# A change to a kernel

A Trainium2 kernel in raw Bass. Each change is traced through the code before it is run; then its result is given, and at the end why.

## The inputs

From the reference program:

~~~python
kernel_name = 'mk_conv_seq_d4_conv_nhwc256_ffa9a0'
~~~

The reference program's inputs, by name, type and shape:

~~~text
x: float32 [2, 64, 64, 256]
L0_conv_Wq: float32 [256, 256]
L0_conv_Wk: float32 [256, 256]
L0_conv_Wv1: float32 [256, 256]
L0_conv_Wv2: float32 [256, 256]
L0_conv_Wo: float32 [256, 256]
L0_conv_ln_agg_g: float32 [256]
L0_conv_ln_agg_b: float32 [256]
L0_conv_W1: float32 [256, 512]
L0_conv_b1: float32 [512]
L0_conv_W2: float32 [512, 256]
L0_conv_b2: float32 [256]
L0_conv_ln_out_g: float32 [256]
L0_conv_ln_out_b: float32 [256]
L1_conv_ln_gamma: float32 [256]
L1_conv_ln_beta: float32 [256]
L1_conv_w_q: float32 [256, 256]
L1_conv_b_q: float32 [256]
L1_conv_w_k: float32 [256, 256]
L1_conv_b_k: float32 [256]
L1_conv_w_v: float32 [256, 256]
L1_conv_b_v: float32 [256]
L1_conv_w_p: float32 [256, 256]
L1_conv_b_p: float32 [256]
L2_conv_Wq: float32 [256, 256]
L2_conv_Wk: float32 [256, 256]
L2_conv_Wv1: float32 [256, 256]
L2_conv_Wv2: float32 [256, 256]
L2_conv_Wo: float32 [256, 256]
L2_conv_ln_agg_g: float32 [256]
L2_conv_ln_agg_b: float32 [256]
L2_conv_W1: float32 [256, 512]
L2_conv_b1: float32 [512]
L2_conv_W2: float32 [512, 256]
L2_conv_b2: float32 [256]
L2_conv_ln_out_g: float32 [256]
L2_conv_ln_out_b: float32 [256]
L3_conv_kernel: float32 [3, 3, 256]
~~~

## The kernel

This version passes the check below. Parts that the changes do not touch are left out, as marked.

~~~python
from contextlib import ExitStack
import numpy as np
import concourse.bass as bass
from concourse import mybir
F32 = mybir.dt.float32
F32R = mybir.dt.float32r
ALU = mybir.AluOpType
ACT = mybir.ActivationFunctionType
AX_X = mybir.AxisListType.X
AX_XY = mybir.AxisListType.XY
P = 128
B, N, E, H = 2, 64, 256, 8
D = E // H
# ... lines 14 to 16 left out
R = P // D
# ... lines 18 to 26 left out
TOK = N * N
# ... lines 28 to 45 left out
CREDIT = 96
def after(step, per=1, nth=None):
    return step.number * per + (per if nth is None else nth) + CREDIT
def slot_after(step, dmas=1):
    return (step.pair + 1) * (16 * dmas) + CREDIT
def credit(nc, sems):
    with nc.Block() as block:
        @block.gpsimd
        def _(pool):
            for sem in sems:
                pool.sem_inc(sem, CREDIT)
# ... lines 57 to 59 left out
        def _(pool):
            for sem in sems:
                pool.sem_clear(sem)
def settle(eng, sem):
    eng.sem_inc(sem, 1)
def inverse_root(eng, lib, variance, root, to, tmp, sem, step):
    lib.reciprocal(to, root).then_inc(sem, 1)
    eng.wait_ge(sem, after(step, 5, 1))
    lib.tensor_tensor(tmp, to, to, ALU.mult).then_inc(sem, 1)
    eng.wait_ge(sem, after(step, 5, 2))
    lib.tensor_tensor(tmp, tmp, variance, ALU.mult).then_inc(sem, 1)
    eng.wait_ge(sem, after(step, 5, 3))
    lib.tensor_scalar(tmp, tmp, -0.5, 1.5, ALU.mult, ALU.add).then_inc(sem, 1)
    eng.wait_ge(sem, after(step, 5, 4))
    lib.tensor_tensor(to, to, tmp, ALU.mult).then_inc(sem, 1)
    eng.wait_ge(sem, after(step, 5))
def high_part(lib, to, of):
    return lib.tensor_copy(to, of)
def triangle_layer(nc, consts, x, w, out, name):
    with ExitStack() as ctx:
# ... lines 80 to 83 left out
        psum = ctx.enter_context(nc.psum_tensor(f"{name}_psum", [P, 8, BANK], F32))
# ... lines 85 to 91 left out
        scores = sb("scores", [P, R * N, N])
        scores_i = scores[:, :, :].rearrange("p (r i) l -> p r i l", r=R)
        neg_max = sb("neg_max", [P, R * N])[:, :]
        neg_max_i = neg_max.rearrange("p (r i) -> p r i", r=R)
        work = sb("work", [P, 15744])
        at = [0]
        def part(n):
            at[0] += n
            assert at[0] <= 15744
            return work[:, at[0] - n:at[0]]
        x_row = [part(2 * E).rearrange("p (t c) -> p t c", t=2) for _ in range(2)]
        x_col = [part(2 * E).rearrange("p (t c) -> p t c", t=2) for _ in range(2)]
# ... lines 104 to 112 stand in the diff
        v1_diag = part(E * 32)
        prod_d = [part(CU * N) for _ in range(2)]
        prod_p = [part(CU * N) for _ in range(2)]
        a_sb = [part(HPOOL * N) for _ in range(2)]
        probs = part(2 * R * N)
        x_pair, x_res, x_pairT, hn, hT, on = (part(E) for _ in range(6))
        o_sb = part(REGIONS * P).rearrange("p (k i j) -> p k i j", k=REGIONS, i=2)
        reluT = part(F)
# ... lines 121 to 131 left out
        with nc.Block() as block:
            @block.sync
            def _(sp):
                for dst, src in ((wv1, w["Wv1"]), (w1, w["W1"]), (w2, w["W2"])):
                    sp.dma_start(dst[:, :, :], src.rearrange("(k p) n -> p k n", p=P)).then_inc(weights_in, 16)
                wo_rows = w["Wo"].rearrange("(k q g) n -> g q k n", k=REGIONS, g=4)
                for g in range(4):
                    for i in range(2):
                        rows = slice(32 * g + 16 * i, 32 * g + 16 * i + 16)
                        sp.dma_start(wo[rows, :, :], wo_rows[g]).then_inc(weights_in, 16)
                for dst, src in ((agg_g, w["ln_agg_g"]), (agg_b, w["ln_agg_b"]), (b1, w["b1"]), (b2, w["b2"])):
                    sp.dma_start(dst[:, :], src.rearrange("(k p) -> p k", p=P), allow_slow_non_contiguous=True).then_inc(weights_in, 16)
                for dst, src in ((out_g, w["ln_out_g"]), (out_b, w["ln_out_b"])):
                    sp.dma_start(dst[:, :], src.rearrange("(a n) -> a n", a=1).to_broadcast([P, E])).then_inc(weights_in, 16)
            @block.tensor
            def _(pe):
                pe.wait_ge(weights_in, 16 * WEIGHTS)
                for f in range(FC):
                    for k in range(KC):
                        mm = nc.tensor.matmul(psum[:, 0, f:f + 1], w1[:, k, f * P:f * P + P], b2[:, k:k + 1],
                                              start=(k == 0), stop=(k == KC - 1))
                mm.then_inc(b1_mm, 1)
            @block.vector
            def _(dve):
                for i in range(2):
                    ins = nc.vector.tensor_reduce(row_mask[:, i:i + 1],
                                                  eye.rearrange("p (g i q) -> p i g q", g=4, i=2)[:, i], AX_XY, ALU.add)
                ins.then_inc(mask_made, 1)
                dve.wait_ge(b1_mm, 1)
                nc.vector.tensor_tensor(b1[:, :], b1[:, :], psum[:, 0, 0:FC], ALU.subtract).then_inc(b1_made, 1)
                nc.vector.tensor_tensor(agg_b[:, :], agg_b[:, :], b2[:, :], ALU.add).then_inc(b_made, 1)
# ... lines 163 to 170 stand in the diff
                 "probs_ready", "a_mm", "a_copy", "d_ready", "p_ready", "unit_mm",
                 "o_copy", "wo_mm", "h0_ready", "stats1", "mean1", "stats2",
                 "mean2", "root", "rstd", "hn_ready", "hT_mm", "hT_copy", "w1_mm",
                 "relu_ready", "w2_mm", "on_ready", "scaled", "out_ready", "out_stored",
                 "settled", "sp_settled")
        s = {k: sem(k) for k in names}
        credit(nc, s.values())
        rows_in, cols_in = (s["rows_in0"], s["rows_in1"]), (s["cols_in0"], s["cols_in1"])
        with nc.Fori(0, B) as b:
            def group_steps(eng, body):
                half = b * (GROUPS // 2)
                body(Step(half, -1), None)
                for g in range(2):
                    body(Step(half, g), (0, g))
                with eng.Fori(0, GROUPS // 2 - 2) as i:
                    for u in range(2):
                        body(Step(half + i, 2 + u), (i, 2 + u))
                for g in (GROUPS - 2, GROUPS - 1):
                    body(Step(half, g), (0, g))
# ... lines 190 to 196 stand in the diff
                        sp.wait_ge(s["xT_mm"], after(g - 2))
                        for t in range(2):
                            sp.dma_start(x_row[g.slot][:, t, :],
                                         x_toks[bass.ds(b, 1), bass.ds(i * 2 + t, 1)].rearrange("a s p c -> p (a s c)")
                                         ).then_inc(rows_in[g.slot], 16)
                            for j in range(2):
                                sp.dma_start(x_col[g.slot][N * j:N * j + N, t, :],
                                             x_cols[bass.ds(b, 1), bass.ds(i * 2 + t, 1), j].rearrange("a s r c -> r (a s c)")
                                             ).then_inc(cols_in[g.slot], 16)
                    half = b * (GROUPS // 2)
                    load(Step(half, 0), 0)
                    for dst, src in ((wq, w["Wq"]), (wk, w["Wk"]), (wv2, w["Wv2"])):
                        sp.dma_start(dst, src.rearrange("(k p) n -> p k n", p=P)).then_inc(s["qkv_in"], 16)
                    load(Step(half, 1), 1)
                    with sp.Fori(0, GROUPS // 2 - 1) as i:
                        for u in range(2):
# ... lines 213 to 221 stand in the diff
                        nxt = g + 1
                        if where is None or g.odd < GROUPS - 1:
                            pe.wait_ge(rows_in[nxt.slot], slot_after(nxt, 2))
                            pe.wait_ge(cols_in[nxt.slot], slot_after(nxt, 4))
                            pe.wait_ge(s["rowT_copy"], after(nxt - 1))
                            pe.wait_ge(s["colT_copy"], after(nxt - 1))
                            for bank, src in ((t_bank[0], x_row[nxt.slot]), (t_bank[1], x_col[nxt.slot])):
                                for k in range(KC):
                                    for t in range(2):
                                        c = (k * 2 + t) * P
# ... lines 232 to 238 stand in the diff
                                                          wv2[:, k, :], start=(k == 0), stop=(k == KC - 1))
                            mm.then_inc(s["v2_mm"], 1)
                        if where is None or g.odd < GROUPS - 1:
                            if where is None:
                                pe.wait_ge(s["qkv_in"], (b + 1) * 48 + CREDIT)
# ... lines 244 to 251 stand in the diff
                                    for k in range(KC):
                                        mm = nc.tensor.matmul(psum[:, bank, t * 2 * P:(t + 1) * 2 * P],
                                                              wt[:, k, t * P:t * P + P], src[:, k],
                                                              start=(k == 0), stop=(k == KC - 1))
# ... lines 256 to 270 stand in the diff
                def _(act):
                    def body(g, where):
                        nxt = g + 1
                        if where is None or g.odd < GROUPS - 1:
                            act.wait_ge(s["xT_mm"], after(nxt))
                            act.wait_ge(s["qk_mm"], after(nxt - 1))
                            nc.scalar.activation(rowT[:, :, :], psum[:, t_bank[0], :].rearrange("p (k n) -> p k n", k=KC),
                                                 ACT.Copy).then_inc(s["rowT_copy"], 1)
                        if where is not None:
                            i, u = where
                            act.wait_ge(s["v2_mm"], after(g))
                            for odd in range(2):
                                of = v2_psum[N * odd:N * odd + N, :, :]
                                for twice in range(2):
                                    rows = slice(N * twice, N * twice + N)
                                    to = v2[rows, :, bass.ds((i * 2 + u) * 4, 4)].rearrange("p n (a b) -> p b n a", b=2)[:, odd]
                                    ins = nc.scalar.activation(to, of.rearrange("p a n -> p n a"), ACT.Copy)
                            ins.then_inc(s["v2_copy"], 1)
                        if where is None or g.odd < GROUPS - 1:
                            act.wait_ge(s["qk_mm"], after(nxt))
                            act.wait_ge(s["scores_mm"], after(nxt - 2))
# ... lines 292 to 312 stand in the diff
                    def body(g, where):
                        nxt = g + 1
                        if where is None or g.odd < GROUPS - 1:
                            dve.wait_ge(s["xT_mm"], after(nxt))
                            dve.wait_ge(s["v2_mm"], after(nxt - 2))
                            nc.vector.tensor_copy(colT[nxt.slot], psum[:, t_bank[1], :].rearrange("p (k n) -> p k n", k=KC)
                                                  ).then_inc(s["colT_copy"], 1)
                        if where is not None and where[1] > 0:
# ... lines 321 to 335 stand in the diff
                        nc.vector.tensor_reduce(group_max, scores[:, :, bass.ds((i * 2 + u) * 4, 4)], AX_X, ALU.max
                                                ).then_inc(s["group_max"], 1)
                        dve.wait_ge(s["group_max"], after(g))
                        nc.vector.tensor_tensor(neg_max, neg_max, group_max, ALU.max).then_inc(s["maxima"], 1)
                    def after_maxima(g):
                        return g.number + 2 * b + 2 + CREDIT
                    nc.vector.memset(neg_max, float(np.finfo(np.float32).min)).then_inc(s["maxima"], 1)
                    group_steps(dve, body)
# ... lines 344 to 346 left out
                    nc.vector.tensor_scalar(neg_max, neg_max, -1.0 / float(np.sqrt(D)), None, ALU.mult
# ... lines 348 to 351 left out
            ND, NPL = len(ORDINAL["D"]), len(ORDINAL["P"])
            LOW = P
            LAST_LOW = ORDINAL["D"][LOW // CU - 1]
            A, OW, T, V, Y, X, Z = (0, 1), 2, 3, 4, 5, 6, 7
# ... lines 356 to 360 left out
            def first_channel(u):
                e = UNITS[u]
                return (0 if e == "D" else HD * D) + ORDINAL[e].index(u) * CU
            def pair_steps(eng, body):
# ... lines 365 to 370 left out
                with eng.Fori(0, HALF - 2) as i:
# ... lines 372 to 375 left out
            def single_steps(eng, body):
# ... lines 377 to 382 left out
                with eng.Fori(2, PAIRS - 2) as n:
# ... lines 384 to 386 left out
            def after_root(n, nth=5, per=5):
                return (n.number + b - 1) * per + nth + CREDIT
# ... lines 389 to 395 left out
            with nc.Block() as block:
                @block.sync
                def _(sp):
                    def load_pair(m, i):
                        sp.wait_ge(s["pairT_mm"], after(m - 1))
                        sp.dma_start(x_pair, x_toks[bass.ds(b, 1), bass.ds(i, 1)].rearrange("a s p c -> p (a s c)")
                                     ).then_inc(s["pair_in"], 16)
                    def load_res(m, i):
                        sp.wait_ge(s["h0_ready"], after(m - 1))
                        sp.dma_start(x_res, x_toks[bass.ds(b, 1), bass.ds(i, 1)].rearrange("a s p c -> p (a s c)")
                                     ).then_inc(s["res_in"], 16)
                    def store(m, i):
                        sp.wait_ge(s["out_ready"], after(m))
                        sp.dma_start(out_toks[bass.ds(b, 1), bass.ds(i, 1)].rearrange("a s p c -> p (a s c)"),
# ... lines 410 to 428 left out
                def _(pe):
                    def unit(n, u):
                        if UNITS[u] == "D":
                            k = ORDINAL["D"].index(u)
# ... lines 433 to 451 left out
                    def body(n, prep, units, dense, last, i):
# ... lines 453 to 488 left out
                        if prep:
                            pe.wait_ge(s["probs_ready"], after(nxt))
                            a_bank = psum[:, T, :].rearrange("p (t r j) -> p t r j", t=2, r=R)
                            for r in range(R):
# ... lines 493 to 520 left out
                def _(act):
                    def body(n, prep, units, dense, last, i):
                        nxt, prv, old = n + 1, n - 1, n - 2
                        if last:
                            act.wait_ge(s["w1_mm"], after(old))
                            act.wait_ge(s["w2_mm"], after(old - 1))
                            for f in range(FC):
                                ins = nc.scalar.activation(reluT[:, f * P:f * P + P], psum[:, Z, f * P:f * P + P],
                                                           ACT.Relu, bias=b1[:, f:f + 1])
                            ins.then_inc(s["relu_ready"], 1)
                        if prep:
                            act.wait_ge(s["a_copy"], after(nxt - 1))
                            for c in range(2 * R):
                                r, ii = divmod(c, 2)
                                ins = nc.scalar.activation(
                                    psum[:, T, c * N:c * N + N],
                                    scores_i[:, r, bass.ds((i + 1) * 2 + ii, 1), :].rearrange("p a l -> p (a l)"),
                                    ACT.Exp, bias=neg_max_i[:, r, bass.ds((i + 1) * 2 + ii, 1)], scale=1.0 / float(np.sqrt(D)),
                                    accum_out=sums[nxt.slot][:, c:c + 1])
                            ins.then_inc(s["exp_ready"], 1)
# ... lines 541 to 546 left out
                        if prep:
                            act.wait_ge(s["pairT_mm"], after(nxt))
                            act.wait_ge(s["v1_mm"], after(nxt - 1))
                            nc.scalar.activation(x_pairT, psum[:, V, 0:E], ACT.Copy).then_inc(s["pairT_copy"], 1)
# ... lines 551 to 555 left out
                        if prep:
# ... lines 557 to 559 left out
                            nc.scalar.activation(a_sb[nxt.slot], psum[:, T, HD * N:H * N], ACT.Copy)
                            nc.scalar.activation(psum[:, A[nxt.slot], 0:HD * N], psum[:, T, 0:HD * N], ACT.Copy
# ... lines 562 to 567 left out
                        if dense:
                            act.wait_ge(s["hT_mm"], after(prv))
                            act.wait_ge(s["w2_mm"], after(prv - 1))
                            for k in range(KC):
                                ins = nc.scalar.activation(hT[:, k * P:k * P + P], psum[:, Y, k * P:k * P + P], ACT.Identity,
                                                           bias=agg_b[:, k:k + 1], scale=agg_g[:, k:k + 1])
                            ins.then_inc(s["hT_copy"], 1)
                        if prep:
                            act.wait_ge(s["v1_mm"], after(nxt))
                            act.wait_ge(s["v1_diag_zero"], b + 1 + CREDIT)
                            act.wait_ge(s["unit_mm"], after(nxt - 1, NU, LAST_LOW + 1))
                            put_v1(0).then_inc(s["v1_low"], 1)
                        if units:
                            act.wait_ge(s["unit_mm"], after(n, NU))
                            act.wait_ge(s["wo_mm"], after(n - 1))
                            for ii in range(2):
                                ins = nc.scalar.activation(o_sb[:, :, ii, :],
                                                           psum[:, OW, 0:E].rearrange("p (k j) -> p k j", k=REGIONS),
                                                           ACT.Copy, scale=row_mask[:, ii:ii + 1])
                            ins.then_inc(s["o_copy"], 1)
# ... lines 588 to 590 left out
                    def put_v1(upper):
                        for ii in range(2):
                            rows = slice(N * ii, N * ii + N)
                            first = v1_diag[rows, LOW * 32 * upper + 16 * ii:]
                            to = bass.AP(first.tensor, first.offset,
                                         [list(first.ap[0]), [64 * 32, 2], [4 * 32 + 1, 16], [32, 4]])
                            ins = nc.scalar.activation(to, psum[rows, V, E + LOW * upper:E + LOW * upper + LOW].rearrange(
                                "p (k q g) -> p k q g", k=2, g=4), ACT.Copy)
                        return ins
                    pair_steps(act, body)
                @block.vector
                def _(dve):
                    def unit(n, k):
# ... lines 604 to 606 left out
                        dve.wait_ge(s["unit_mm"], product_free(n, k, "D"))
                        nc.vector.tensor_tensor(prod_d[k % 2].rearrange("p (d j) -> p d j", d=CU), v2[:, c:c + CU, :],
                                                psum[:, A[n.slot], (c // D) * N:(c // D + 1) * N].unsqueeze(1).to_broadcast([P, CU, N]),
                                                ALU.mult).then_inc(s["d_ready"], 1)
                    def body(n, prep, units, dense, last, i):
                        nxt, prv, old = n + 1, n - 1, n - 2
                        if isinstance(i, int) and i == -1:
                            nc.vector.memset(psum[:, X, E:E + 8], 1.0).then_inc(s["small_set"], 1)
                            nc.vector.memset(eps, EPS_TRI).then_inc(s["small_set"], 1)
                            dve.wait_ge(s["small_set"], b * 2 + 2 + CREDIT)
# ... lines 617 to 627 left out
                        if prep:
# ... lines 629 to 632 left out
                            nc.vector.tensor_tensor(probs.rearrange("p (c l) -> p c l", c=2 * R),
                                                    psum[:, T, :].rearrange("p (c l) -> p c l", c=2 * R),
                                                    inv.unsqueeze(2).to_broadcast([P, 2 * R, N]), ALU.mult
# ... lines 636 to 671 left out
                def _(pool):
                    def unit(n, k):
                        c = HD * D + k * CU
                        h = c // D - HD
# ... lines 676 to 696 left out
def global_layer(nc, consts, x, w, xn_dram, q_dram, out):
# ... lines 698 to 701 left out
    with ExitStack() as ctx:
# ... lines 703 to 706 left out
        psum = ctx.enter_context(nc.psum_tensor("global_psum", [P, 8, BANK], F32))
# ... lines 708 to 718 left out
        def part(n):
            at[0] += n
            return work[:, at[0] - n:at[0]]
        x_in = [part(T4 * E).rearrange("p (t c) -> p t c", t=T4) for _ in range(2)]
        centred = part(T4 * E).rearrange("p (t c) -> p t c", t=T4)
        xn = [part(T4 * E).rearrange("p (t c) -> p t c", t=T4) for _ in range(2)]
        xnT = part(KC * BANK).rearrange("p (k n) -> p k n", k=KC)
        qT_out = [part(KC * BANK).rearrange("p (k n) -> p k n", k=KC) for _ in range(2)]
        k_sum = part(KC * BANK).rearrange("p (k n) -> p k n", k=KC)
        v_sum = part(T4 * E).rearrange("p (t c) -> p t c", t=T4)
        stats, mv = part(T4 * 6), part(T4 * 2)
        rstd, root, tmp, variance = (part(T4) for _ in range(4))
        at[0] = 0
        rows = [part(TOK) for _ in range(2)]
        qT = [part(KC * P).rearrange("p (k n) -> p k n", k=KC) for _ in range(2)]
        xn_in = [part(E) for _ in range(2)]
        xn_bp = [part(E) for _ in range(2)]
        y = [part(E) for _ in range(2)]
        maxima, row_max = part(CHUNK), part(1)
        neg_max = [part(1) for _ in range(2)]
        EXPS = 4
        sums, total = [part(EXPS) for _ in range(2)], part(1)
        inv = [part(1) for _ in range(2)]
# ... lines 742 to 750 left out
            def _(sp):
                n = 0
                for dst, src in ((wq, w["w_q"]), (wk, w["w_k"]), (wv, w["w_v"]), (wp, w["w_p"])):
                    sp.dma_start(dst[:, :, :], src.rearrange("(k p) n -> p k n", p=P)).then_inc(weights_in, 16)
                    n += 1
                for dst, src in ((bq, w["b_q"]), (bk, w["b_k"]), (bv, w["b_v"])):
                    sp.dma_start(dst[:, :], src.rearrange("(k p) -> p k", p=P), allow_slow_non_contiguous=True).then_inc(weights_in, 16)
                    n += 1
                for dst, src in ((gamma, w["ln_gamma"]), (beta, w["ln_beta"]), (bp, w["b_p"])):
                    sp.dma_start(dst[:, :], src.rearrange("(a n) -> a n", a=1).to_broadcast([P, E])).then_inc(weights_in, 16)
                    n += 1
                sp.wait_ge(weights_in, 16 * n)
            WEIGHTS = 10
            @block.tensor
            def _(pe):
                pe.wait_ge(weights_in, 16 * WEIGHTS)
                for k in range(KC):
                    for m in range(KC):
                        mm = nc.tensor.transpose(psum[:, 0, (m * KC + k) * P:(m * KC + k + 1) * P], wv[:, k, m * P:m * P + P], eye)
                mm.then_inc(wvT_mm, 1)
                pe.wait_ge(wvT_copy, 1)
                for k in range(KC):
                    for m in range(KC):
                        nc.tensor.matmul(psum[:, 1, k * E:(k + 1) * E], wvT[:, m, k * P:k * P + P], wp[:, m, :],
                                         start=(m == 0), stop=(m == KC - 1))
                pe.wait_ge(bv_wide, 1)
                for m in range(KC):
                    mm = nc.tensor.matmul(psum[:, 2, 0:E], bv_rows[:, m, 0:P], wp[:, m, :],
                                          start=(m == 0), stop=(m == KC - 1))
                mm.then_inc(fold_mm, 1)
            @block.vector
            def _(dve):
                dve.wait_ge(weights_in, 16 * WEIGHTS)
                nc.vector.tensor_copy(bv_rows[:, :, 0:P], bv[:, :].unsqueeze(2).to_broadcast([P, KC, P])).then_inc(bv_wide, 1)
                dve.wait_ge(wvT_mm, 1)
                nc.vector.tensor_copy(wvT[:, :, 0:E], psum[:, 0, :].rearrange("p (m c) -> p m c", m=KC)).then_inc(wvT_copy, 1)
                dve.wait_ge(fold_mm, 1)
                nc.vector.tensor_copy(wv[:, :, :], psum[:, 1, :].rearrange("p (k n) -> p k n", k=KC)).then_inc(fold_copy, 1)
                nc.vector.tensor_tensor(bp[:, :], bp[:, :], psum[:, 2, 0:E], ALU.add).then_inc(bp_total, 1)
                dve.wait_ge(fold_copy, 1)
                dve.wait_ge(bp_total, 1)
        names = ("x_in0", "x_in1", "xn_out0", "xn_out1", "q_out0", "q_out1", "stats", "mean", "variance", "root", "rstd",
                 "centred", "scaled", "xn_ready", "xT_mm", "xT_copy", "qk_mm", "v_mm", "q_copy", "k_sum", "k_high", "k_low", "v_sum", "v_high", "v_low",
                 "qT_in0", "qT_in1", "res_in0", "res_in1", "res_ready", "scores_mm", "scores_copy",
# ... lines 795 to 801 left out
        with nc.Fori(0, B) as b:
            def group_steps(eng, body):
                half = b * (G // 2)
                body(Step(half, -1), None, True, False)
                with eng.Fori(0, G // 2 - 1) as i:
# ... lines 807 to 810 left out
            with nc.Block() as block:
                @block.sync
                def _(sp):
                    def load(g, i):
                        sp.wait_ge(s["centred"], after(g - 2, T4))
                        sp.dma_start(x_in[g.slot], toks[bass.ds(b, 1), bass.ds(i, 1)].rearrange("a g (t p) c -> p (a g t) c", p=P)
                                     ).then_inc(x_loaded[g.slot], 16)
                    def store(g, i):
                        sp.wait_ge(s["xn_ready"], after(g))
                        sp.dma_start(xn_toks[bass.ds(b, 1), bass.ds(i, 1)].rearrange("a g (t p) c -> p (a g t) c", p=P),
                                     xn[g.slot]).then_inc(xn_stored[g.slot], 16)
                        sp.wait_ge(s["q_copy"], after(g, KC))
                        for k in range(KC):
                            sp.dma_start(q_dram[bass.ds(b, 1), k, :, bass.ds(i * BANK, BANK)].rearrange("a p n -> p (a n)"),
# ... lines 825 to 840 left out
                def _(dve):
                    def norm(g):
                        dve.wait_ge(x_loaded[g.slot], slot_after(g))
                        dve.wait_ge(s["centred"], after(g - 1, T4))
                        for t in range(T4):
                            ins = nc.vector.bn_stats(stats[:, 6 * t:6 * t + 6], x_in[g.slot][:, t, :])
                        ins.then_inc(s["stats"], 1)
                        dve.wait_ge(s["stats"], after(g))
                        settle(dve, s["settled"])
                        for t in range(T4):
                            ins = nc.vector.bn_aggr(mv[:, 2 * t:2 * t + 2], stats[:, 6 * t:6 * t + 6])
                        ins.then_inc(s["mean"], 1)
# ... lines 853 to 861 left out
                    def body(g, i, ahead, now):
                        if ahead:
                            norm(g + 1)
                        if now:
                            keys, tiles = bass.ds(i * BANK, BANK), bass.ds(i * T4, T4)
# ... lines 867 to 876 left out
                def _(pool):
                    def body(g, i, low):
                        pool.wait_ge(s["centred"], after(g, T4))
                        pool.wait_ge(xn_stored[(g - 2).slot], slot_after(g - 2))
                        pool.wait_ge(s["xT_mm"], after(g - 1))
# ... lines 882 to 888 left out
                    def split(g, i):
                        pool.wait_ge(s["k_high"], after(g))
                        keys, tiles = bass.ds(i * BANK, BANK), bass.ds(i * T4, T4)
# ... lines 892 to 904 left out
                def _(pe):
                    def body(g, i, ahead, now):
                        if now:
                            pe.wait_ge(s["xT_copy"], after(g, KC))
                            pe.wait_ge(s["q_copy"], after(g - 1, KC))
# ... lines 910 to 915 left out
                            mm.then_inc(s["qk_mm"], 1)
# ... lines 917 to 924 left out
                        if ahead:
# ... lines 926 to 930 left out
                            mm.then_inc(s["xT_mm"], 1)
                    group_steps(pe, body)
                @block.scalar
                def _(act):
                    def body(g, i, ahead, now):
                        if now:
                            act.wait_ge(s["xT_mm"], after(g))
                            act.wait_ge(s["v_mm"], after(g - 1))
                            for k in range(KC):
                                nc.scalar.activation(xnT[:, k, :], psum[:, k, :], ACT.Copy).then_inc(s["xT_copy"], 1)
                        if ahead:
                            act.wait_ge(s["variance"], after(g + 1))
                            nc.scalar.activation(root, variance, ACT.Sqrt).then_inc(s["root"], 1)
                        if now:
                            act.wait_ge(s["qk_mm"], after(g))
                            act.wait_ge(q_stored[(g - 2).slot], slot_after(g - 2, KC))
                            for k in range(KC):
                                nc.scalar.activation(qT_out[g.slot][:, k, :], psum[:, 2 + k, :], ACT.Identity,
                                                     bias=bq[:, k:k + 1]).then_inc(s["q_copy"], 1)
                            act.wait_ge(s["k_low"], after(g - 1))
                            for k in range(KC):
                                nc.scalar.activation(k_sum[:, k, :], psum[:, 4 + k, :], ACT.Identity,
                                                     bias=bk[:, k:k + 1]).then_inc(s["k_sum"], 1)
                    group_steps(act, body)
# ... lines 955 to 957 left out
            def tile_steps(eng, body):
# ... lines 959 to 961 left out
                with eng.Fori(0, HALF - 2) as i:
# ... lines 963 to 968 left out
            with nc.Block() as block:
                @block.sync
                def _(sp):
                    def load(m, i):
                        sp.wait_ge(s["q_low"], after(m - 2))
                        sp.dma_start(qT[m.slot], q_dram[bass.ds(b, 1), :, :, bass.ds(i * P, P)].rearrange("a k p n -> p (a k) n")
                                     ).then_inc(qT_loaded[m.slot], 16)
                    def load_res(m, i):
                        sp.wait_ge(s["res_ready"], after(m - 2))
                        sp.dma_start(xn_in[m.slot], xn_tiles[bass.ds(b, 1), bass.ds(i, 1)].rearrange("a s p c -> p (a s c)")
                                     ).then_inc(res_loaded[m.slot], 16)
                    def store(m, i):
                        sp.wait_ge(s["y_ready"], after(m))
                        sp.dma_start(out_tiles[bass.ds(b, 1), bass.ds(i, 1)].rearrange("a s p c -> p (a s c)"),
# ... lines 983 to 1003 left out
                def _(pe):
                    def body(n, scores, probs, dense, i):
                        nxt, prv = n + 1, n - 1
                        def run(what, c):
                            if what == "S" and scores:
                                if c == 0:
                                    pe.wait_ge(s["q_low"], after(nxt))
                                if c >= 2:
                                    pe.wait_ge(s["scores_copy"], after(nxt, CHUNK, c - 1))
                                else:
                                    pe.wait_ge(s["scores_copy"], after(nxt - 1, CHUNK, CHUNK + c - 1))
                                keys = slice(c * BANK, (c + 1) * BANK)
# ... lines 1016 to 1019 left out
                                mm.then_inc(s["scores_mm"], 1)
                            if what == "T" and probs:
# ... lines 1022 to 1026 left out
                                for t in range(T4):
                                    mm = nc.tensor.transpose(psum[:, TB[c % 2], t * P:t * P + P],
                                                             rows[n.slot][:, c * BANK + t * P:c * BANK + (t + 1) * P], eye)
# ... lines 1030 to 1045 left out
                def _(act):
                    def body(n, scores, probs, dense, i):
                        nxt, prv = n + 1, n - 1
                        for c in range(CHUNK):
                            if scores:
                                act.wait_ge(s["scores_mm"], after(nxt, CHUNK, c + 1))
                                if c == 0:
                                    act.wait_ge(s["pT_mm"], after(nxt - 2, CHUNK))
                                nc.scalar.activation(rows[nxt.slot][:, c * BANK:(c + 1) * BANK], psum[:, SB[c % 2], :],
                                                     ACT.Copy).then_inc(s["scores_copy"], 1)
                        if scores:
                            act.wait_ge(s["neg_max"], after(nxt))
                            for e in range(EXPS):
                                part_ = rows[nxt.slot][:, e * (TOK // EXPS):(e + 1) * (TOK // EXPS)]
                                nc.scalar.activation(part_, part_, ACT.Exp, bias=neg_max[nxt.slot], scale=scale,
                                                     accum_out=sums[nxt.slot][:, e:e + 1]).then_inc(s["exp_ready"], 1)
                    tile_steps(act, body)
                @block.vector
                def _(dve):
                    def split_q(m):
                        dve.wait_ge(qT_loaded[m.slot], slot_after(m))
                        dve.wait_ge(s["scores_mm"], after(m - 2, CHUNK))
                        high_part(nc.vector, q_high[:, m.slot], qT[m.slot]).then_inc(s["q_high"], 1)
                        dve.wait_ge(s["q_high"], after(m))
                        nc.vector.tensor_tensor(q_low[:, m.slot], qT[m.slot], q_high[:, m.slot].bitcast(F32), ALU.subtract
                                                ).then_inc(s["q_low"], 1)
                    def body(n, scores, probs, dense, i):
# ... lines 1073 to 1084 left out
                        for at_, op in enumerate(ORDER):
                            what, c = op[0], int(op[1:])
                            if what == "S" and scores:
                                dve.wait_ge(s["scores_copy"], after(nxt, CHUNK, c + 1))
                                nc.vector.tensor_reduce(maxima[:, c:c + 1], rows[nxt.slot][:, c * BANK:(c + 1) * BANK],
# ... lines 1090 to 1115 left out
                def _(pool):
                    with pool.Fori(0, HALF) as i:
                        for u in range(2):
                            m = Step(b * HALF + i, u)
                            pool.wait_ge(res_loaded[m.slot], slot_after(m))
                            pool.wait_ge(s["y_ready"], after(m - 1 - u))
                            nc.gpsimd.tensor_tensor(xn_bp[m.slot], xn_in[m.slot], bp[:, :], ALU.add
                                                    ).then_inc(s["res_ready"], 1)
        clear(nc, [weights_in, wvT_mm, wvT_copy, bv_wide, fold_mm, fold_copy, bp_total, *s.values()])
def conv_layer(nc, consts, x, taps, out):
    G = N // 8
    NP = N + 2
    with ExitStack() as ctx:
# ... lines 1129 to 1132 left out
        psum = ctx.enter_context(nc.psum_tensor("conv_psum", [P, 8, BANK], F32))
# ... lines 1134 to 1141 left out
        names = ("taps_in", "cleared", "x_in0", "x_in1", "xT_mm", "image_copy", "summed", "products", "back_mm", "back_copy", "out0", "out1", "sp_settled")
# ... lines 1143 to 1147 left out
        with nc.Block() as block:
            @block.sync
            def _(sp):
                for k in range(KC):
                    sp.dma_start(tap[:, k, :], taps.rearrange("a b (k p) -> k p (a b)", p=P)[k], allow_slow_non_contiguous=True).then_inc(s["taps_in"], 16)
                sp.wait_ge(s["taps_in"], 16 * KC + CREDIT)
            @block.gpsimd
            def _(pool):
                nc.gpsimd.memset(image[:, 0, :], 0.0).then_inc(s["cleared"], 1)
            @block.vector
            def _(dve):
                nc.vector.memset(image[:, 1, :], 0.0).then_inc(s["cleared"], 1)
                dve.wait_ge(s["cleared"], 2 + CREDIT)
# ... lines 1161 to 1164 left out
        with nc.Fori(0, B) as b:
            half = b * (G // 2)
            def steps(eng, body):
                for g in range(-2, 2):
                    body(Step(half, g), g, True, g >= 0)
                with eng.Fori(0, G // 2 - 2) as i:
# ... lines 1171 to 1174 left out
            with nc.Block() as block:
                @block.sync
                def _(sp):
                    def load(g, i):
                        sp.wait_ge(s["xT_mm"], after(g - 2))
                        sp.dma_start(x_in[g.slot][:, :, :], toks[bass.ds(b, 1), bass.ds(i, 1)].rearrange("a g (t p) c -> p (a g t) c", p=P)
                                     ).then_inc(x_loaded[g.slot], 16)
                    def store(g, i):
                        sp.wait_ge(s["back_copy"], after(g))
                        sp.dma_start(out_toks[bass.ds(b, 1), bass.ds(i, 1)].rearrange("a g (t p) c -> p (a g t) c", p=P),
                                     tile[g.slot][:, :, :]).then_inc(stored[g.slot], 16)
                    for g in range(4):
                        load(Step(half, g), g)
                    with sp.Fori(0, G // 2 - 2) as i:
                        for u in range(2):
                            load(Step(half + i, 4 + u), i * 2 + 4 + u)
                            store(Step(half + i, u), i * 2 + u)
                    for g in range(G - 4, G):
                        store(Step(half, g), g)
                    for g in (G - 2, G - 1):
                        sp.wait_ge(stored[g % 2], slot_after(Step(half, g)))
                    settle(sp, s["sp_settled"])
                @block.tensor
                def _(pe):
                    def body(g, i, ahead, now):
                        nxt = g + 2
                        if ahead:
# ... lines 1202 to 1207 left out
                            mm.then_inc(s["xT_mm"], 1)
# ... lines 1209 to 1223 left out
                def _(act):
                    def body(g, i, ahead, now):
                        if now:
                            act.wait_ge(s["image_copy"], rows_in(g, i))
                            act.wait_ge(s["back_mm"], after(g - 2))
                            for q, (dy, dx) in enumerate(PROD):
                                for k in range(KC):
                                    nc.scalar.activation(prod[g.slot][:, q, k, :].rearrange("p (r c) -> p r c", c=N),
                                                         img[:, k, bass.ds(i * 8 + dy, 8), dx:dx + N], ACT.Copy,
                                                         scale=tap[:, k, dy * 3 + dx:dy * 3 + dx + 1]).then_inc(s["products"], 1)
                        if ahead:
                            nxt = g + 2
                            act.wait_ge(s["xT_mm"], after(nxt))
                            for k in range(KC):
                                nc.scalar.activation(img[:, k, bass.ds((i + 2) * 8 + 1, 8), 1:N + 1],
                                                     psum[:, 2 * nxt.slot + k, :].rearrange("p (r c) -> p r c", c=N), ACT.Copy
# ... lines 1240 to 1251 left out
                def _(dve):
                    def body(g, i, ahead, now):
                        if now:
                            dve.wait_ge(s["image_copy"], rows_in(g, i))
                            dve.wait_ge(s["back_mm"], after(g - 2))
                            for a, (dy, dx) in enumerate(SUMS):
                                for k in range(KC):
                                    to = acc[g.slot][:, k, :].rearrange("p (r c) -> p r c", c=N)
                                    plus = img[:, k, bass.ds(i * 8 + 1, 8), 1:N + 1] if a == 0 else to
                                    if a:
                                        dve.wait_ge(s["summed"], after(g, NS, (a - 1) * KC + k + 1))
                                    nc.vector.scalar_tensor_tensor(
                                        out=to, in0=img[:, k, bass.ds(i * 8 + dy, 8), dx:dx + N],
                                        scalar=tap[:, k, dy * 3 + dx:dy * 3 + dx + 1], in1=plus,
                                        op0=ALU.mult, op1=ALU.add).then_inc(s["summed"], 1)
                    steps(dve, body)
def conv_seq_kernel(nc, x, l0, l1, l2, taps, ident, pick, out):
    x1, x2, x3, xn = (nc.dram_tensor(k, (B, N, N, E), F32).ap() for k in ("x1", "x2", "x3", "xn"))
    q_dram = nc.dram_tensor("qT", (B, KC, P, TOK), F32).ap()
# ... lines 1271 to 1276 left out
            def _(sp):
                sp.dma_start(consts["eye"][:, :], ident[:, P:2 * P]).then_inc(consts_in, 16)
                sp.wait_ge(consts_in, 16)
# ... lines 1280 to 1301 left out
~~~

## The check

Each version is built for the chip and then run in the instruction-level simulator with its race detector on. The run must end, and the outputs must be finite and agree with the reference within bounds. A version can fail by a data race, a semaphore race, a deadlock, NaN or inf, wrong values, a read of memory that it has not written, or a refusal by the build. The simulator fills memory that was never written with NaN and refuses most reads of bytes that still belong to an earlier tile.

## Change 1, to the kernel above

~~~diff
--- before.py
+++ after.py
@@ -104,9 +104,7 @@
         rowT = part(KC * 2 * P).rearrange("p (k n) -> p k n", k=KC)
         colT = [part(KC * 4 * N).rearrange("p (k n) -> p k n", k=KC) for _ in range(2)]
         kT = [part(2 * 2 * P).rearrange("p (t n) -> p t n", t=2) for _ in range(2)]
-        q_diag_all = part(2 * 2 * 4 * R * N)
-        q_diag = [q_diag_all[:, k * 8 * R * N:(k + 1) * 8 * R * N].rearrange("p (t l r i) -> p t l r i", t=2, l=4, r=R)
-                  for k in range(2)]
+        qT = [part(2 * 2 * P).rearrange("p (t n) -> p t n", t=2) for _ in range(2)]
         wq, wk, wv2 = (part(KC * E).rearrange("p (k n) -> p k n", k=KC) for _ in range(3))
         group_max = part(R * N)
         at[0] = 0
@@ -163,8 +161,8 @@
                 dve.wait_ge(b1_made, 1)
                 dve.wait_ge(b_made, 1)
                 dve.wait_ge(mask_made, 1)
-        names = ("qkv_in", "rows_in0", "rows_in1", "cols_in0", "cols_in1", "diag_zero", "xT_mm", "rowT_copy",
-                 "colT_copy", "v2_mm", "v2_copy", "qk_mm", "kT_copy", "q0_copy", "q1_copy",
+        names = ("qkv_in", "rows_in0", "rows_in1", "cols_in0", "cols_in1", "xT_mm", "rowT_copy",
+                 "colT_copy", "v2_mm", "v2_copy", "qk_mm", "kT_copy", "q_copy",
                  "scores_mm", "scores_copy", "group_max", "maxima",
                  "pair_in", "res_in", "v1_diag_zero", "small_set", "pairT_mm",
                  "pairT_copy", "v1_mm", "v1_low", "v1_high", "exp_ready", "inv_ready",
@@ -190,7 +188,7 @@
             with nc.Block() as block:
                 t_bank, qk_bank = (0, 1), (2, 3)
                 v2_psum = psum[:, 4, :].rearrange("p (a n) -> p a n", a=2)
-                s_psum = psum[:, 6:8, :].rearrange("p a n -> p (a n)")
+                s_psum = psum[:, 4:8, 0:E]
                 @block.sync
                 def _(sp):
                     def load(g, i):
@@ -213,9 +211,6 @@
                             load(Step(half + i, 2 + u), i * 2 + 2 + u)
                     sp.wait_ge(weights_in, 16 * WEIGHTS)
                     settle(sp, s["sp_settled"])
-                @block.gpsimd
-                def _(pool):
-                    nc.gpsimd.memset(q_diag_all, 0.0).then_inc(s["diag_zero"], 1)
                 @block.tensor
                 def _(pe):
                     def body(g, where):
@@ -232,7 +227,7 @@
                                         mm = nc.tensor.transpose(psum[:, bank, c:c + P], src[:, t, k * P:k * P + P], eye)
                             mm.then_inc(s["xT_mm"], 1)
                         if where is not None:
-                            pe.wait_ge(s["v2_copy"], after(g - 1))
+                            pe.wait_ge(s["scores_copy"], after(g - 1))
                             for a in range(2):
                                 for k in range(KC):
                                     mm = nc.tensor.matmul(v2_psum[:, a, :], colT[g.slot][:, k, a * P:(a + 1) * P],
@@ -244,8 +239,7 @@
                             pe.wait_ge(s["rowT_copy"], after(nxt))
                             pe.wait_ge(s["colT_copy"], after(nxt))
                             pe.wait_ge(s["kT_copy"], after(nxt - 1))
-                            pe.wait_ge(s["q0_copy"], after(nxt - 1))
-                            pe.wait_ge(s["q1_copy"], after(nxt - 1))
+                            pe.wait_ge(s["q_copy"], after(nxt - 1))
                             for bank, wt, src in ((qk_bank[0], wq, colT[nxt.slot]),
                                                   (qk_bank[1], wk, rowT[:, :, :])):
                                 for t in range(2):
@@ -256,15 +250,16 @@
                             mm.then_inc(s["qk_mm"], 1)
                         if where is not None:
                             pe.wait_ge(s["kT_copy"], after(g))
-                            pe.wait_ge(s["q0_copy"], after(g))
-                            pe.wait_ge(s["q1_copy"], after(g))
-                            pe.wait_ge(s["scores_copy"], after(g - 1))
+                            pe.wait_ge(s["q_copy"], after(g))
+                            pe.wait_ge(s["v2_copy"], after(g))
                             for l in range(4):
-                                for t in range(2):
-                                    mm = nc.tensor.matmul(s_psum[N * t:N * t + N, l * R * N:(l + 1) * R * N],
-                                                          kT[g.slot][:, t, l * N:l * N + N],
-                                                          q_diag[g.slot][:, t, l].rearrange("p r i -> p (r i)"),
-                                                          start=True, stop=True)
+                                for r in range(R):
+                                    for t in range(2):
+                                        rows = slice(D * r, D * r + D)
+                                        mm = nc.tensor.matmul(s_psum[N * t:N * t + N, r, l * N:l * N + N],
+                                                              kT[g.slot][rows, t, l * N:l * N + N],
+                                                              qT[g.slot][rows, t, l * N:l * N + N],
+                                                              start=True, stop=True, tile_position=(D * r, N * t))
                             mm.then_inc(s["scores_mm"], 1)
                     group_steps(pe, body)
                 @block.scalar
@@ -292,21 +287,11 @@
                             nc.scalar.activation(kT[nxt.slot][:, :, :],
                                                  psum[:, qk_bank[1], :].rearrange("p (t n) -> p t n", t=2),
                                                  ACT.Copy).then_inc(s["kT_copy"], 1)
-                            if where is None:
-                                act.wait_ge(s["diag_zero"], b + 1 + CREDIT)
-                            for r in range(2):
-                                ins = q_copy(nc.scalar, nxt, r)
-                            ins.then_inc(s["q0_copy"], 1)
                         if where is not None:
                             act.wait_ge(s["scores_mm"], after(g))
-                            nc.scalar.activation(scores[:, :, bass.ds((i * 2 + u) * 4, 4)],
-                                                 s_psum.rearrange("p (l n) -> p n l", l=4), ACT.Copy
+                            nc.scalar.activation(scores_i[:, :, :, bass.ds((i * 2 + u) * 4, 4)],
+                                                 s_psum.rearrange("p r (l i) -> p r i l", l=4), ACT.Copy
                                                  ).then_inc(s["scores_copy"], 1)
-                    def q_copy(eng, g, r):
-                        rows = slice(D * r, D * r + D)
-                        return eng.activation(q_diag[g.slot][rows, :, :, r, :],
-                                              psum[rows, qk_bank[0], :].rearrange("p (t l i) -> p t l i", t=2, l=4),
-                                              ACT.Copy)
                     group_steps(act, body)
                 @block.vector
                 def _(dve):
@@ -321,15 +306,9 @@
                             max_over_l(g - 1, where[0], where[1] - 1)
                         if where is None or g.odd < GROUPS - 1:
                             dve.wait_ge(s["qk_mm"], after(nxt))
-                            dve.wait_ge(s["kT_copy"], after(nxt))
-                            if where is None:
-                                dve.wait_ge(s["diag_zero"], b + 1 + CREDIT)
-                            dve.wait_ge(s["q0_copy"], after(nxt))
-                            for r in range(2, R):
-                                rows = slice(D * r, D * r + D)
-                                ins = nc.vector.tensor_copy(q_diag[nxt.slot][rows, :, :, r, :],
-                                                            psum[rows, qk_bank[0], :].rearrange("p (t l i) -> p t l i", t=2, l=4))
-                            ins.then_inc(s["q1_copy"], 1)
+                            dve.wait_ge(s["scores_mm"], after(nxt - 2))
+                            nc.vector.tensor_copy(qT[nxt.slot], psum[:, qk_bank[0], :].rearrange("p (t n) -> p t n", t=2)
+                                                  ).then_inc(s["q_copy"], 1)
                     def max_over_l(g, i, u):
                         dve.wait_ge(s["scores_copy"], after(g))
                         dve.wait_ge(s["maxima"], after_maxima(g - 1))
~~~

### Trace

1. The diff in order.
 - Work area: `q_diag_all` (4096 words) and its views go, `qT` (two slots of 512 words) comes.
 - Names: `diag_zero`, `q0_copy` and `q1_copy` go, `q_copy` comes.
 - `s_psum`: banks 6-7 in full become columns 0:256 of banks 4-7.
 - The Pool memset block goes.
 - PE: the v2 matmul waits `scores_copy` of g-1 in place of `v2_copy`. The qk matmul waits one `q_copy`. The scores matmul waits `q_copy` and `v2_copy` of g, and becomes 32 matmuls with K=32 and a tile position.
 - ACT: two q copies go, and the scores copy changes its pattern.
 - DVE: copies q in full, waits `scores_mm` of nxt-2 and no longer waits `kT_copy`.

2. Space. `q_diag_all` was 2*2*4*4*64 = 4096 words and `qT` is 1024, so the first overlay shrinks by 3072. After `at[0] = 0` the second overlay is untouched. No growth.

3. Who writes `qT` before its first read? DVE writes `qT[nxt.slot]`, all 128 partitions and 512 words, from `psum[:, qk_bank[0], :]`. The qk matmul fills `t*2*P:(t+1)*2*P` for t=0,1, which is the whole bank. PE reads rows 32r..32r+31 after `q_copy` of g. Every byte is covered, and without zero padding no memset is needed, so the loss of `diag_zero` leaves no read without a writer in the printed lines.

4. Values. With H=8 and D=32, R=4. The qk output is [channel within half t, t, token l*64+i]. Head t*4+r owns channels t*128+32r.. of it, so rows `D*r:D*r+D` at index t are that head. Formerly the other rows met zeros in `q_diag`; now K is only those 32 rows, giving the same sum. Old output: partition 64t+j, column l*256+r*64+i. New output: partition 64t+j, bank 4+r, column l*64+i. The ACT copy views it as `p r (l i) -> p r i l` and writes `scores_i[:, r, i, l]`, where `scores_i` splits the same `(r i)` axis. Example: r=2, i=5, l=3 sits in bank 6, column 197, and goes to row 2*64+5=133, l offset 3. The old form put n=133 at the same place.

5. Operand legality. Source free dims are (4, step 512), (64, step 1), (4, step 64); the destination has three as well. `put_v1` already gives ACT three free dims, so the form is accepted. The source is fp32 in PSUM and the destination SBUF. Each matmul writes 64 columns within one 2 KiB bank. Operand partitions start at 0/32/64/96 in SBUF and outputs at 0 or 64. The positions (32r, 64t) match those starts, which is the Trainium skill's TensorE page condition for row and column tiles.

6. Could two row tiles meet in one bank? The PSUM page warns that writes from different row tiles into one bank × quadrant collide even though both are on TensorE. Trip l=0: r=0 writes bank 4 (partitions 0-63, then 64-127), r=1 bank 5, r=2 bank 6, r=3 bank 7. At l=1, r=0 returns to bank 4, again row tile 0. Bank 4+r therefore sees only row tile r, and the t pair are column tiles on disjoint partitions. The collision is excluded by the index `s_psum[..., r, ...]`. Each product has `start=True, stop=True` with no accumulation, so cleared written-bits cost nothing.

7. Bank 4 is now shared with `v2_psum`. Does anything overwrite v2 before ACT copies it? Scores of g wait `v2_copy` after(g), and ACT increments it on the last of the four reads. In the other direction, v2 of g+1 waits `scores_copy` after(g), the ACT read of banks 4-7. The dropped `v2_copy(g-1)` wait is implied: scores of g-1 waited for it and `scores_copy(g-1)` follows. ACT is in order too. Meanwhile PE may run transposes in banks 0-1, away from the ACT read of 4-7.

8. Is the score increment on the last matmul enough? `mm.then_inc(s["scores_mm"], 1)` sits on l=3, r=3, t=1. The TensorE page says matmuls complete in program order even when tiled, so it covers all 32.

9. Banks 2 and 3: DVE reads only bank 2 and ACT only bank 3, so the lost `kT_copy` wait exposes no collision. PE's next qk waits `kT_copy` and `q_copy` of nxt-1, closing both overwrites.

10. Slot reuse of `qT`: at nxt=2 DVE waits `scores_mm` of step 0, value 1+96=97, before writing slot 0. At nxt=15 it waits for step 13. For b=1, nxt=0, the number is 16, so the wait is on step 14, value 111, already reached. Counts: `q_copy` rises for nxt=0..15, sixteen per b, as `scores_copy` does for g=0..15. At b=0, g=0 v2 waits `scores_copy` after(-1)=96, met by the credit. At b=1 it is 112, met by the first sixteen.

11. Is there a cycle? Middle trip g=5. PE: transposes of 6, then v2(5) waits `scores_copy(4)`. ACT's body(4) does kT copy(5), then scores copy(4). Their sources qk(5) and scores(4) both come from PE body(4), already issued. ACT body(5): rowT(6), v2 copy(5), then kT(6) waiting qk(6). PE qk(6) needs rowT(6), colT(6), kT(5), q(5): rowT(6) precedes ACT's v2 wait, and DVE's colT(6) needs xT(6) and v2(4). DVE then does the maximum of 4, needing `scores_copy(4)`, and q(6) needs qk(6) and scores(4). PE scores(5) needs kT(5), q(5), v2 copy(5). Every edge points backwards. At g=-1 no v2 or scores run, and at g=15 no prefetch is asked for, so neither end hangs.

12. Removed Pool block: its only increment, `diag_zero`, loses both printed waiters. The phase boundary is still the end of `nc.Block()`. The later Pool work on `v1_diag` uses `v1_diag_zero`, unchanged. After the credit, each new semaphore has one incrementing engine, DVE for `q_copy`.

13. Weighing: no fault follows from the printed lines. The riskiest new access is the scores matmul into bank 4, shared with v2 and row-tiled; `pe.wait_ge(s["v2_copy"], after(g))`, the v2 wait on `scores_copy`, and one bank per row tile close it. What remains is a builder rule about fp32 tiled matmuls, on which the Trainium skill does not say anything hostile. The forecast is a pass.

Verdict before the run: it passes the check (chance of passing: 90 in 100).

### Result

The version passed the check. It also gave the right result on a Trainium2 chip.

## Why change 1 passed

A near version failed with a data race:

~~~text
PsumBankConflict: PSUM bank conflict (core 0): Activation READ(tri0_psum) and the earlier PE WRITE(tri0_psum) both use PSUM bank 4, partitions 0-31, and nothing orders them: the earlier instruction is PE instruction #45 and engine Activation is only synchronized with PE instructions through #36.
Prior Instruction I-474 :  PE Matmult wait:S[tri0_scores_copy]>=R[PE_tmp_407] out=[dt.float32@tri0_psum_set+2048:[[4096, 64], [1, 64]]] in=[dt.float32@tri0_work_set+4608:[[15744, 32], [1, 64]], dt.float32@tri0_work_set+3584:[[15744, 32], [1, 64]]] start_tensor_calc=True stop_tensor_calc=True tile_size=(32, 64) tile_position=(0, 0) 
[cut]
~~~

From that version to this one:

~~~diff
--- before.py
+++ after.py
@@ -188,5 +188,5 @@
             with nc.Block() as block:
                 t_bank, qk_bank = (0, 1), (2, 3)
-                v2_psum = psum[:, 4:6, E:2 * E]
+                v2_psum = psum[:, 4, :].rearrange("p (a n) -> p a n", a=2)
                 s_psum = psum[:, 4:8, 0:E]
                 @block.sync
@@ -228,5 +228,5 @@
                             mm.then_inc(s["xT_mm"], 1)
                         if where is not None:
-                            pe.wait_ge(s["v2_copy"], after(g - 1))
+                            pe.wait_ge(s["scores_copy"], after(g - 1))
                             for a in range(2):
                                 for k in range(KC):
@@ -252,5 +252,5 @@
                             pe.wait_ge(s["kT_copy"], after(g))
                             pe.wait_ge(s["q_copy"], after(g))
-                            pe.wait_ge(s["scores_copy"], after(g - 1))
+                            pe.wait_ge(s["v2_copy"], after(g))
                             for l in range(4):
                                 for r in range(R):
~~~

The easiest place to break is PSUM bank 4, which `v2_psum` and `s_psum` now share. ACT reads v2 of g there, and PE writes the scores of g there. `pe.wait_ge(s["v2_copy"], after(g))` before the score matmuls keeps the write behind the read, since that semaphore rises on the last of ACT's four v2 copies. In the other direction `pe.wait_ge(s["scores_copy"], after(g - 1))` holds v2 of g until ACT has read the previous scores.

The near version put v2 in columns `E:2 * E` of banks 4 and 5, beside the scores, and its score matmuls waited for `kT_copy` and `q_copy` of g and `scores_copy` of g-1, none of which follows ACT's v2 copy of g. The message shows PE I-474, waiting on `tri0_scores_copy`, writing at offset 2048 = 4 * 512, bank 4 column 0, with `tile_position=(0, 0)`: the first score matmul. The Activation read is cut from the message, but the counts identify it as the v2 copy. ACT is synchronized through PE #36, and the eight qk matmuls (#37 to #44) stand between the last v2 matmul and the first score matmul, #45. ACT's scores copy would have waited for `scores_mm`. Disjoint columns do not help. The deciding rule is the PSUM page's, which the message agrees with: two engines must be ordered per bank and quadrant, not per address. The near version's v2 matmul also waited only `v2_copy` of g-1, leaving ACT's scores read unordered with it; not run as a separate failure.

The trace in hindsight. The forecast was right. Step 7 decided it: it paired each writer of bank 4 with the other buffer's reader and found both waits, and it showed why the dropped `v2_copy` wait of g-1 is implied. Step 6 rightly cleared row tiles by giving each its own bank. Step 12 calls the later `v1_diag` work Pool's, which rests on left-out lines. Step 13 left open a builder rule about fp32 tiled matmuls; the build and the chip run settle that for these shapes.

To carry over. When two PSUM buffers come to share a bank, check for each engine's write a wait on the other buffer's last reader, in both directions, even where their columns are disjoint.
